# A change to a kernel

A Trainium2 kernel in raw Bass. Each change is traced through the code before it is run; then its result is given, and at the end why.

## The inputs

From the reference program:

~~~python
kernel_name = 'mk_gnn_preln_d4_gnn_r8_75f967'
~~~

The reference program's inputs, by name, type and shape:

~~~text
x: float32 [12500, 128]
src: int32 [200000]
dst: int32 [200000]
edge_attr_16: float32 [200000, 16]
edge_attr_6: float32 [200000, 6]
edge_type_8: int32 [200000]
L0_gnn_Wq: float32 [128, 128]
L0_gnn_bq: float32 [128]
L0_gnn_Wk: float32 [128, 128]
L0_gnn_bk: float32 [128]
L0_gnn_Wv: float32 [128, 128]
L0_gnn_bv: float32 [128]
L0_gnn_Ws: float32 [128, 128]
L0_gnn_bs: float32 [128]
L0_gnn_Wg: float32 [384, 1]
L0_gnn_bg: float32 [1]
L0_gnn_gamma: float32 [128]
L0_gnn_beta: float32 [128]
L0_gnn_alpha: float32 []
L1_gnn_weight: float32 [8, 128, 128]
L1_gnn_self_weight: float32 [128, 128]
L2_gnn_W_edge: float32 [16, 128]
L2_gnn_b_edge: float32 [128]
L2_gnn_W1: float32 [128, 256]
L2_gnn_b1: float32 [256]
L2_gnn_gamma: float32 [256]
L2_gnn_beta: float32 [256]
L2_gnn_W2: float32 [256, 128]
L2_gnn_b2: float32 [128]
L3_gnn_W: float32 [128, 128]
L3_gnn_b: float32 [128]
L3_gnn_We: float32 [6, 128]
L3_gnn_be: float32 [128]
~~~

## The kernel

This version passes the check below. Parts that the changes do not touch are left out, as marked.

~~~python
from contextlib import ExitStack
import numpy as np
import concourse.bass as bass
from concourse import mybir
from concourse.alu_op_type import AluOpType as ALU
P = 128
F = 128
N = 12500
E = 200000
R = 8
H = 4
D = F // H
D1 = D + 1
HD = H * D1
W = -(-N // P)
NP = W * P
ET = -(-E // P)
LAST = N - (W - 1) * P
GT = 4
RING = 8
NREC = 4
RG = 4
BT = RG * GT
TILES = -(-(ET * P + W * (P - 1)) // P)
GROUPS = -(-TILES // BT) * RG
NT = GROUPS * GT
BLOCKS = NT // BT
CH = 32
CHUNKS = -(-ET // CH)
QUARTERS = 4
# ... lines 31 to 37 stand in the diff
IDX, IDX8, LOC, TYP, ONE, ATT = range(6)
CD = ATT + 6
CS = ATT + 16
NONE = -1.0e30
EPS = 1e-5
F32, BF16, I32, I16 = mybir.dt.float32, mybir.dt.bfloat16, mybir.dt.int32, mybir.dt.int16
ACT = mybir.ActivationFunctionType
AX = mybir.AxisListType.X
SIDES = ("dst", "src")
FAR = {"dst": "src", "src": "dst"}
COLS = {"dst": CD, "src": CS}
def wide(ap, n):
    return ap.unsqueeze(2).to_broadcast([ap.shape[0], ap.shape[1], n])
def over(ap, m):
    return ap.unsqueeze(1).to_broadcast([ap.shape[0], m, ap.shape[1]])
def row_of(ap):
    return ap.rearrange("(a n) -> a n", a=1)
def windows_of(e, win, first, n):
    return e.bass.values_load_multi_w_load_instructions(win[0:1, first:first + n], engines=[e.engine],
                                                        min_val=0, max_val=W, skip_runtime_bounds_check_because=
                                                        "each is a sum of W comparisons, each 0 or 1")[1]
class Kernel:
    pass
def build_program(nc, a, out):
    ctx = ExitStack()
    with ctx:
        k = Kernel()
        k.nc, k.a, k.out = nc, a, out
        k.sem = lambda name: ctx.enter_context(nc.semaphore(name))
        k.sb = lambda name, shape, dt=F32: ctx.enter_context(nc.sbuf_tensor(name, shape, dt))
        dram = lambda name, shape: nc.dram_tensor(name, shape, F32).ap()
        k.rec = {"dst": dram("rec_dst", [P, NT, CD]), "src": dram("rec_src", [P, NT, CS])}
        k.raw_src = dram("raw_src", [P, ET, CS])
# ... lines 71 to 73 left out
        k.kept = dram("kept_rows", [P, W, 2 * F])
        k.hidden = dram("hidden", [P, 2, NP])
        k.banks = ctx.enter_context(nc.psum_tensor("banks", [P, 8, 512], F32))
        k.psum = [k.banks[:, i, :] for i in range(8)]
        k.totals = k.banks[:, 0:2, :].rearrange("p b n -> p (b n)")[:, 0:(W + 1) * R].rearrange("p (w r) -> p w r", r=R)
        k.win = {"dst": k.sb("win_dst", [1, NT], I32), "src": k.sb("win_src", [1, NT], I32)}
        k.row_src = k.sb("row_src", [P, ET], I32)
        k.s_rec = [k.sem(f"s_rec{i}") for i in range(NREC)]
        k.rec_base = 0
        k.s_ring = [k.sem(f"s_ring{i}") for i in range(RING)]
        k.ring_base = 0
        k.s_store = [k.sem(f"s_store{i}") for i in range(4)]
        k.store_base = [0] * 4
        k.s_mark, k.s_product, k.s_sum = k.sem("s_mark"), k.sem("s_product"), k.sem("s_sum")
        k.s_weigh, k.s_flat, k.s_look, k.s_turn = (k.sem(f"s_{n}") for n in ("weigh", "flat", "look", "turn"))
        k.passes = k.relations = 0
        k.s_var, k.s_std, k.s_norm, k.s_h = (k.sem(f"s_{n}") for n in ("var", "std", "norm", "h"))
# ... lines 91 to 96 stand in the diff
        part = lambda n: k.acc_flat[:, 0:(W + 1) * n].rearrange("p (w n) -> p w n", n=n)
# ... lines 98 to 106 stand in the diff
        gine_tables(k)
        sum_pass(k, "src", k.acc17, 17)
        gine_end(k)
        sum_pass(k, "dst", k.acc7, 7)
        edge_conv_end(k)
def scratch(k, ctx, phase):
    return lambda name, shape, dt=F32: ctx.enter_context(k.nc.sbuf_tensor(f"{name}_{phase}", shape, dt))
def constants(k):
    k.col_i = k.sb("col_i", [P, P], I32)
    k.col = k.sb("col", [P, P])
# ... lines 117 to 120 left out
    k.before = k.sb("before", [P, P])
    s_made, s_cast = k.sem("s_made"), k.sem("s_cast")
    def gpsimd(e):
        e.iota(k.col_i[:, :], [[1, P]], base=0, channel_multiplier=0).then_inc(s_made, 1)
        e.memset(k.ones[:, :], 1.0).then_inc(s_made, 1)
        e.memset(k.ident[:, :], 0.0).then_inc(s_made, 1)
        e.wait_ge(s_made, 3)
        e.affine_select(out=k.ident[:, :], in_=k.ident[:, :], compare_op=ALU.not_equal, fill=1.0, base=0,
                        pattern=[[-1, P]], channel_multiplier=1).then_inc(s_made, 1)
        e.affine_select(out=k.before[:, :], in_=k.ones[:, :], compare_op=ALU.is_ge, fill=0.0, base=-1,
                        pattern=[[1, P]], channel_multiplier=-1).then_inc(s_made, 1)
    def vector(e):
        e.wait_ge(s_made, 5)
        e.tensor_copy(k.col[:, :], k.col_i[:, :]).then_inc(s_cast, 1)
        e.tensor_copy(k.ident_b[:, :], k.ident[:, :]).then_inc(s_cast, 1)
        e.wait_ge(s_cast, 2)
        e.tensor_scalar(k.none4[:, :, :], over(k.ident_b[:, :], H), NONE, None, ALU.mult).then_inc(s_cast, 1)
# ... lines 138 to 140 left out
def sort_steps():
    first, done = CHUNKS * 3 // 10, 0
    span = CHUNKS - first
    for j in range(CHUNKS):
        yield "dst", j
        if j < first:
            continue
        for m in range(CHUNKS * (j - first) // span, CHUNKS * (j + 1 - first) // span):
            yield "src", m
        for w in range(done, W * (j + 1 - first) // span):
            yield "window", w
        done = W * (j + 1 - first) // span
def chunk(j):
# ... lines 154 to 159 stand in the diff
    a = k.a
    with ExitStack() as ctx:
        sb = scratch(k, ctx, "sort")
        typ_i = sb("typ_i", [P, ET], I32)
        typ = sb("typ", [P, ET])
        node = {s: sb(f"node_{s}", [P, ET], I32) for s in SIDES}
        idx8 = {s: sb(f"idx8_{s}", [P, ET], I32) for s in SIDES}
        loc = {s: sb(f"loc_{s}", [P, ET]) for s in SIDES}
        row = {"dst": sb("row_dst", [P, ET], I32), "src": k.row_src}
        tmp_i = sb("tmp_i", [P, ET], I32)
        win = {s: sb(f"win_{s}", [P, ET], BF16) for s in SIDES}
        hit = sb("hit", [P, 2, ET], BF16)
        slot = sb("slot", [P, ET])
        mark = sb("mark", [P, 5, QN], BF16)
        before_b = sb("before_b", [P, P], BF16)
# ... lines 175 to 183 stand in the diff
        base = sb("base", [W, 1])
        end_col = sb("end_col", [W, 1])
        step_i = sb("step_i", [W, NT], I32)
        passed = sb("passed", [W, NT])
# ... lines 188 to 193 stand in the diff
        stats = sb("stats", [P, 2, C7, 6])
# ... lines 195 to 206 stand in the diff
        s_out = {s: [k.sem(f"s_out_{s}{i}") for i in range(2)] for s in SIDES}
        s_x = [k.sem(f"s_x{i}") for i in range(2)]
        s_ht, s_tr, s_mm, s_qv, s_kept = (k.sem(f"s_{n}") for n in ("ht", "tr", "mm", "qv", "kept"))
        s_kstore = [k.sem(f"s_kstore{i}") for i in range(4)]
        attr = {"src": a["edge_attr_16"].rearrange("(p t) c -> p t c", p=P), "dst": a["edge_attr_6"].rearrange("(p t) c -> p t c", p=P)}
        x_rows = a["x"].rearrange("(w p) f -> p w f", p=P)
        qv_rows = k.table_qv.rearrange("(w p) f -> w p f", p=P)
        flat_dst = k.rec["dst"].rearrange("p t c -> (p t) c")
        at = {}
        chunks = W // C7
        units = [(q, w) for q in range(QUARTERS) for w in range(W)]
        U = len(units)
        AHEAD = 3
        def ranks(e):
            n = 0
            def then(i):
                nonlocal n
                n += 1
                i.then_inc(s_rank, 1)
            def follow():
                e.wait_ge(s_rank, n)
            def columns(s):
                follow()
                then(e.tensor_scalar(tmp_i[:, :], node[s][:, :], 7, None, ALU.arith_shift_right))
                follow()
                then(e.tensor_copy(win[s][:, :], tmp_i[:, :]))
                follow()
# ... lines 234 to 238 left out
            for i, s in enumerate(SIDES):
# ... lines 240 to 257 left out
                for q in range(QUARTERS):
                    c, m = quarter(q)
                    follow()
                    seen = k.psum[q][0:W, 0:m]
# ... lines 262 to 287 left out
                for g in range(GROUPS3):
                    for q in range(QUARTERS):
                        m = quarter(q)[1]
                        e.wait_ge(s_placed, (i * GROUPS3 + g) * QUARTERS + q + 1)
                        e.tensor_copy(packed[:, g, q, 0:m], k.psum[q][:, 0:m]).then_inc(s_packed, 1)
                def marked(u):
# ... lines 294 to 297 left out
                    e.tensor_scalar(mark[:, (i * U + u) % 5, 0:m], win[s][:, c:c + m], float(w), None, ALU.is_equal).then_inc(s_begun, 1)
                for u in range(AHEAD):
                    marked(u)
                for u, (q, w) in enumerate(units):
# ... lines 302 to 307 left out
                    e.copy_predicated(slot[:, c:c + m], mark[:, (i * U + u) % 5, 0:m].bitcast(I16), k.psum[4 + u % 4][:, 0:m]).then_inc(s_slot, 1)
                    if w < W - 1:
                        continue
                    to = row[s][:, c:c + m]
                    e.wait_ge(s_slot, i * U + u + 1)
                    then(e.tensor_copy(to, slot[:, c:c + m]))
                    follow()
                    then(e.tensor_scalar(tmp_i[:, c:c + m], to, 7, None, ALU.arith_shift_right))
                    follow()
                    then(e.tensor_scalar(to, to, P - 1, None, ALU.bitwise_and))
                    follow()
                    e.scalar_tensor_tensor(out=to, in0=to, scalar=float(NT), in1=tmp_i[:, c:c + m],
# ... lines 320 to 326 stand in the diff
                for j, c in enumerate(range(0, NT, 512)):
                    m = min(512, NT - c)
# ... lines 329 to 334 stand in the diff
                if kind != "window":
                    continue
                c, i = divmod(w, C7)
                if i == 0:
                    e.wait_ge(s_x[c % 2], 16 * (c // 2 + 1))
# ... lines 340 to 350 stand in the diff
                if i:
                    e.wait_ge(s_rank, at["windows", SIDES[0]])
                for w in range(W):
                    e.wait_ge(s_hit, i * W + w + 1)
                    for q in range(QUARTERS):
# ... lines 356 to 358 left out
                    t.then_inc(s_counted, 1)
                e.wait_ge(s_rank, at["tiles", s])
# ... lines 361 to 363 left out
                e.wait_ge(s_rank, at["parts", s])
                for g in range(GROUPS3):
                    for q in range(QUARTERS):
                        c, m = quarter(q)
                        if g:
                            e.wait_ge(s_packed, (i * GROUPS3 + g - 1) * QUARTERS + q + 1)
# ... lines 370 to 372 left out
                        t.then_inc(s_placed, 1)
                for u, (q, w) in enumerate(units):
                    c, m = quarter(q)
                    g, j = divmod(w, W3)
                    if u == 0:
                        e.wait_ge(s_packed, (i + 1) * GROUPS3 * QUARTERS)
# ... lines 379 to 384 left out
                for j, c in enumerate(range(0, NT, 512)):
                    m = min(512, NT - c)
                    e.wait_ge(s_rank, at["passed", s])
                    e.matmul(k.psum[j][0:1, 0:m], k.ones[0:W, 0:1], passed[:, c:c + m], start=True, stop=True).then_inc(s_passed, 1)
            e.wait_ge(s_rank, at["windows", "src"])
            for w in range(W):
# ... lines 391 to 398 left out
                if w >= 4:
                    e.wait_ge(s_qv, w - 3)
                    e.wait_ge(s_kept, w - 3)
# ... lines 402 to 407 stand in the diff
                e.wait_ge(s_staged1, 2)
                e.wait_ge(s_rank, at["columns"])
            if j >= 2:
                e.wait_ge(s_out[s][b], scattered(j - 2) if s == "dst" else 16 * (j // 2))
            to = stage[s]
            e.copy(to[:, b, 0:n, IDX].bitcast(I32), node[FAR[s]][:, c:c + n])
            e.copy(to[:, b, 0:n, IDX8].bitcast(I32), idx8[s][:, c:c + n])
            e.copy(to[:, b, 0:n, LOC], loc[s][:, c:c + n])
            e.copy(to[:, b, 0:n, TYP], typ[:, c:c + n])
            e.wait_ge(s_att[s][b], 16 * (j // 2 + 1))
            e.copy(to[:, b, 0:n, ATT:], att[s][:, b, 0:n, :]).then_inc(s_staged[s], 1)
        def scalar(e):
            for kind, j in sort_steps():
# ... lines 421 to 441 left out
                e.copy(kept[:, s, F:2 * F], bank[:, 3 * F:4 * F]).then_inc(s_kept, 1)
        def gpsimd(e):
            e.memset(one_col[:, :], 0.0).then_inc(s_steps, 1)
            e.memset(spread_f[:, :], 0.0).then_inc(s_steps, 1)
            e.memset(triple_f[:, :], 1.0).then_inc(s_steps, 1)
            e.wait_ge(s_steps, 3)
            e.memset(one_col[:, W - 1:W], 1.0).then_inc(s_shapes, 1)
            e.affine_select(out=spread_f[:, :], in_=spread_f[:, :], compare_op=ALU.not_equal, fill=1.0, base=2,
                            pattern=[[-1, 3 * P]], channel_multiplier=3).then_inc(s_shapes, 1)
            e.affine_select(out=triple_f[:, :], in_=triple_f[:, :], compare_op=ALU.is_ge, fill=0.0, base=0,
                            pattern=[[-3, W3 + 1]], channel_multiplier=1).then_inc(s_shapes, 1)
            e.wait_ge(s_shapes, 3)
            e.affine_select(out=triple_f[:, :], in_=triple_f[:, :], compare_op=ALU.is_ge, fill=0.0, base=2,
                            pattern=[[3, W3 + 1]], channel_multiplier=-1).then_inc(s_shapes, 1)
            for i, s in enumerate(SIDES):
                e.memset(blank[s][:, :, :], 0.0).then_inc(s_blank, 1)
# ... lines 458 to 463 stand in the diff
            for j in range(CHUNKS):
                b, c, n = chunk(j)
                e.wait_ge(s_staged["dst"], j + 1)
                e.wait_ge(s_row, (c + n - 1) // QN + 1)
                for i in range(n):
                    e.indirect_dma_start(out=flat_dst, out_offset=bass.IndirectOffsetOnAxis(ap=row["dst"][:, c + i:c + i + 1], axis=0),
                                         in_=stage["dst"][:, b, i, :], in_offset=None).then_inc(s_out["dst"][b], 16)
# ... lines 471 to 476 left out
        def sync(e):
            e.dma_start(node["src"][:, :], a["src"].rearrange("(p t) -> p t", p=P)).then_inc(s_in, 16)
            e.dma_start(node["dst"][:, :], a["dst"].rearrange("(p t) -> p t", p=P)).then_inc(s_in, 16)
            e.dma_start(typ_i[:, :], a["edge_type_8"].rearrange("(p t) -> p t", p=P)).then_inc(s_in, 16)
# ... lines 481 to 483 left out
            for i, s in enumerate(SIDES):
                e.wait_ge(s_blank, 2 * i + 2)
                for b in range(BLOCKS):
                    e.dma_start(k.rec[s][:, b * BT:(b + 1) * BT, :], blank[s][:, :, :]).then_inc(s_fill[s], 16)
            for kind, j in sort_steps():
                if kind == "window":
# ... lines 490 to 495 left out
                    e.dma_start(qv_rows[j], qv[:, s, :]).then_inc(k.s_store[s], 16)
# ... lines 497 to 538 left out
class Stream:
    def __init__(self, k, s, recs, far=None):
        self.k, self.rec, self.recs, self.far = k, k.rec[s], recs, far
        self.rec_base, self.ring_base = k.rec_base, k.ring_base
    def load(self, e, c):
        e.dma_start(self.recs[:, c % NREC, :, :], self.rec[:, c * BT:(c + 1) * BT, :]).then_inc(self.k.s_rec[c % NREC], 16)
    def loaded(self, g):
        c = g // RG
        return self.k.s_rec[c % NREC], self.rec_base + 16 * (c // NREC + 1)
    def gather(self, e, g, table, column):
        for t in range(GT):
            index = self.rows(g, column, column + 1)[:, t, :].bitcast(I32)
            e.indirect_dma_start(out=self.far[:, g % RING, t, :], out_offset=None, in_=table,
                                 in_offset=bass.IndirectOffsetOnAxis(ap=index, axis=0)).then_inc(self.k.s_ring[g % RING], 16)
    def gathered(self, g):
        return self.k.s_ring[g % RING], self.ring_base + 16 * GT * (g // RING + 1)
    def rows(self, g, lo, hi):
        t = g % RG * GT
        return self.recs[:, g // RG % NREC, t:t + GT, lo:hi]
    def close(self):
        self.k.rec_base += 16 * (BLOCKS // NREC)
        if self.far is not None:
            self.k.ring_base += 16 * GT * (GROUPS // RING)
# ... lines 562 to 565 left out
def attention_pass(k):
    keys, acc, col = k.x, k.sums, k.col
    top = k.sb("top", [P, W + 1, H])
    with ExitStack() as ctx:
        sb = scratch(k, ctx, "att")
        st = Stream(k, "dst", sb("recs", [P, NREC, BT, CD]), sb("far", [P, RING, GT, 2 * F]))
        win = k.win["dst"]
        hot = sb("hot", [P, 8, GT, P], BF16)
# ... lines 574 to 582 left out
        new_top = sb("new_top", [P, 2, GT, H])
        drop = sb("drop", [P, 4, GT, H])
        over_top = sb("over_top", [P, 2, GT * H])
# ... lines 586 to 592 stand in the diff
        top_rows = k.psum[3][:, 256:256 + GT * H]
        spread = k.banks[:, 4:4 + GT, :]
        flat_src = k.rec["src"].rearrange("p t c -> (p t) c")
        names = ("hot", "chill", "widen", "weight", "fade", "turned", "key", "spread", "top_row", "turn", "mixed_sum", "tops", "acc",
                 "score", "below", "reduce", "mix", "away", "clear", "keys")
        s_hot, s_chill, s_widen, s_weight, s_fade, s_flat, s_key, s_spread, s_top_row, s_turn, s_product, s_top, s_sum, \
# ... lines 599 to 608 stand in the diff
            for c in range(BLOCKS):
# ... lines 610 to 620 stand in the diff
            e.memset(k.acc_flat[:, :], 0.0).then_inc(s_clear, 1)
            e.memset(keys[:, W, :], 0.0).then_inc(s_clear, 1)
            for g in range(GROUPS):
                if g % RG == 0:
                    e.wait_ge(*st.loaded(g))
# ... lines 626 to 639 stand in the diff
                e.wait_ge(s_placed[c % NREC], placed(c))
        def scalar(e):
            for g5, g3, g1 in steps((5, 3, 1)):
                if g5 is not None:
                    e.wait_ge(*st.loaded(g5))
                    if g5 >= 1:
                        e.wait_ge(s_hot, g5)
                    for t in range(GT):
                        i = e.activation(away[:, t, :], col[:, :], ACT.Abs, bias=st.rows(g5, LOC, LOC + 1)[:, t, :], scale=-1.0)
                    i.then_inc(s_away, 1)
                if g3 is not None:
# ... lines 651 to 653 left out
                    e.activation(cold[:, g3 % 2, :, :], hot[:, g3 % 8, :, :], ACT.Copy, bias=1.0, scale=-1.0).then_inc(s_chill, 1)
                if g5 is not None:
# ... lines 656 to 658 left out
                    e.activation(hot[:, g5 % 8, :, :], away[:, :, :], ACT.Relu, bias=k.ones[:, 0:1], scale=-1.0).then_inc(s_hot, 1)
                if g1 is not None:
# ... lines 661 to 663 left out
                    e.copy(hot_f[:, g1 % 2, :, :], hot[:, g1 % 8, :, :]).then_inc(s_widen, 1)
# ... lines 665 to 674 left out
        def tensor(e):
# ... lines 676 to 692 left out
            for g5, g4, g2, g1 in steps((5, 4, 2, 1)):
                if g4 is not None:
                    at = windows_of(e, win, g4 * GT, GT)
# ... lines 696 to 731 left out
        def vector(e):
            at = {}
            e.wait_ge(s_clear, 3)
            def running_top(g, t):
# ... lines 736 to 740 left out
                mine = top[:, bass.ds(at[g][t], 1), :].rearrange("p a h -> p (a h)")
# ... lines 742 to 745 left out
            def fade_sum(g, t):
# ... lines 747 to 749 left out
                mine = acc[:, bass.ds(at[g][t], 1), 0:HD].rearrange("p a (h d) -> p (a h) d", h=H)
# ... lines 751 to 753 left out
            def gather_up(g, t):
                if t == 0:
                    e.wait_ge(s_product, g + 1)
                mine = acc[:, bass.ds(at[g][t], 1), :].rearrange("p a c -> p (a c)")
# ... lines 758 to 764 left out
            for g4, g3, g2, g1, g0 in steps((4, 3, 2, 1, 0)):
# ... lines 766 to 795 left out
                if g3 is not None:
                    e.wait_ge(s_score, 4 * g3 + 3)
                    e.tensor_tensor(s_lo[:, g3 % 2, :], score[:, g3 % 4, :], s_hi[:, g3 % 2, :], ALU.subtract).then_inc(s_score, 1)
                if g0 is not None:
                    fade_sum(g0, 2)
                if g1 is not None:
                    e.wait_ge(s_top_row, g1 + 1)
                    e.tensor_tensor(over_top[:, g1 % 2, :], score[:, g1 % 4, :], top_rows, ALU.subtract).then_inc(s_below, 1)
# ... lines 804 to 809 left out
                if g1 is not None:
# ... lines 811 to 814 left out
                    e.tensor_tensor(mixed[g1 % 2][:, :, :, 0:D], st.far[:, g1 % RING, :, F:2 * F].rearrange("p t (h d) -> p t h d", h=H),
                                    mixed[g1 % 2][:, :, :, D:D1].to_broadcast([P, GT, H, D]), ALU.mult).then_inc(s_mix, 1)
# ... lines 817 to 820 left out
                if g4 is not None:
                    e.wait_ge(s_key, g4 + 1)
                    e.wait_ge(*st.gathered(g4))
                    if g4 >= 1:
                        e.wait_ge(s_score, 4 * (g4 - 1) + 2)
                    e.tensor_tensor(qk[:, :, :], st.far[:, g4 % RING, :, 0:F], key_rows, ALU.mult).then_inc(s_score, 1)
        with k.nc.Block() as block:
            block.sync(sync)
            block.gpsimd(gpsimd)
            block.scalar(scalar)
# ... lines 831 to 885 stand in the diff
        agg, tmp, tmp2 = sb("agg", [P, C7, F]), sb("tmp", [P, C7, F]), sb("tmp2", [P, C7, F])
        den = sb("den", [P, C7, H])
        z = sb("z", [P, 2, C7])
        stats_a, moments_a = sb("stats_a", [P, C7, 6]), sb("moments_a", [P, C7, 2])
# ... lines 890 to 898 stand in the diff
        every = lambda name, n: row_of(a[name]).to_broadcast([P, n])
        sums = k.sums[:, :, 0:HD].rearrange("p w (h d) -> p w h d", h=H)
        xw_rows = k.table_xw.rearrange("(w p r) f -> w p (r f)", p=P, r=R)
        chunks = W // C7
        cnt = k.inverse[:, 0:W, :]
        turns = {}
        def chained(i):
            k.chain += 1
            i.then_inc(k.s_chain, 1)
        def follow(e):
            e.wait_ge(k.s_chain, k.chain)
        def attention_end(e):
            chained(e.tensor_tensor(w_skip[:, :], wg[:, 0, :], wg[:, 2, :], ALU.add))
            chained(e.tensor_tensor(w_agg[:, :], wg[:, 1, :], wg[:, 2, :], ALU.subtract))
            for c in range(chunks):
# ... lines 914 to 935 left out
                e.tensor_tensor(tmp[:, :, :], s, agg[:, :, :], ALU.subtract).then_inc(s_used, 1)
# ... lines 937 to 960 left out
                chained(e.scalar_tensor_tensor(out=tmp[:, :, :], in0=tmp[:, :, :], scalar=0.0, in1=tmp2[:, :, :],
                                               op0=ALU.max, op1=ALU.add))
                follow(e)
                chained(e.tensor_tensor(x, x, tmp[:, :, :], ALU.add))
                yield
            follow(e)
        base = k.rows
        def vector(e):
            e.wait_ge(s_par, 16 * 6)
# ... lines 970 to 975 stand in the diff
            follow(e)
            chained(e.reciprocal(cnt, cnt))
            follow(e)
            chained(e.tensor_tensor(cnt, cnt, seen[:, :, :], ALU.mult))
            chained(e.memset(k.inverse3[:, W, :, :], 0.0))
            follow(e)
            for i in range(3):
                chained(e.tensor_copy(k.inverse3[:, 0:W, i, :], cnt))
                follow(e)
                if i < 2:
                    chained(e.tensor_tensor(cnt, cnt, k.inverse3[:, 0:W, i, :], ALU.subtract))
                    follow(e)
            def norm_rows(c):
                follow(e)
                if c >= 1:
                    e.wait_ge(k.s_h, base + (c - 1) * C7)
# ... lines 992 to 995 left out
            for w in range(W):
# ... lines 997 to 1002 left out
                e.tensor_copy(xw[:, s, 0:4 * F], k.psum[2 + b]).then_inc(s_lo, 1)
# ... lines 1004 to 1007 left out
        def scalar(e):
# ... lines 1009 to 1025 left out
            part = 0
# ... lines 1027 to 1040 left out
            for w in range(W):
# ... lines 1042 to 1049 left out
                e.copy(xw[:, s, 4 * F:8 * F], k.psum[4 + b]).then_inc(s_hi, 1)
                ended(1)
        def tensor(e):
            def turn(w):
                e.wait_ge(k.s_h, base + w + 1)
                if w >= 2:
                    e.wait_ge(s_ht, w - 1)
                e.transpose(k.psum[w % 2][:, 0:P], h[:, w % 2, :], k.ident[:, :]).then_inc(s_tr, 1)
            turn(0)
            for w in range(W):
                b = w % 2
                if w + 1 < W:
                    turn(w + 1)
                if not w:
                    e.wait_ge(s_rest, 32)
                e.wait_ge(s_ht, w + 1)
                if w >= 2:
                    e.wait_ge(s_lo, w - 1)
                e.matmul(k.psum[2 + b], ht[:, b, :], wr[:, 0:4, :].rearrange("p r f -> p (r f)"), start=True, stop=True)
                if w >= 2:
                    e.wait_ge(s_hi, w - 1)
                e.matmul(k.psum[4 + b], ht[:, b, :], wr[:, 4:8, :].rearrange("p r f -> p (r f)"), start=True, stop=True)
# ... lines 1072 to 1078 stand in the diff
            e.dma_start(alpha[:, :], every("L0_gnn_alpha", 1)).then_inc(s_par, 16)
            e.dma_start(gamma[:, :], every("L0_gnn_gamma", F)).then_inc(s_par, 16)
            e.dma_start(beta[:, :], every("L0_gnn_beta", F)).then_inc(s_par, 16)
            e.dma_start(wr[:, :, :], a["L1_gnn_weight"].rearrange("r i o -> i r o")).then_inc(s_rest, 16)
            e.dma_start(ws[:, :], a["L1_gnn_self_weight"]).then_inc(s_rest, 16)
            def fetch(c):
                if c >= 2:
                    e.wait_ge(s_used, c - 1)
                e.dma_start(skip[:, c % 2, :, :], k.kept[:, c * C7:(c + 1) * C7, F:2 * F]).then_inc(s_skip[c % 2], 16)
# ... lines 1088 to 1090 left out
            for w in range(W):
                e.wait_ge(s_lo, w + 1)
                e.wait_ge(s_hi, w + 1)
                e.dma_start(xw_rows[w], xw[:, w % 4, :]).then_inc(k.s_store[w % 4], 16)
                c = w // C7 + 3
                if w % C7 == 2 and c < chunks:
                    fetch(c)
            for s in range(4):
# ... lines 1099 to 1104 stand in the diff
        k.rows += W
        for s in range(4):
            k.store_base[s] += 16 * len(range(s, W, 4))
def relation_pass(k, side):
    with ExitStack() as ctx:
        sb = scratch(k, ctx, f"rel_{side}")
        st = Stream(k, side, sb("recs", [P, NREC, BT, COLS[side]]), sb("far", [P, RING, GT, F]))
        win, acc = k.win[side], k.acc
        hot = sb("hot", [P, 4, GT, P], BF16)
        kind = sb("kind", [P, 4, GT, R])
        hot_t = sb("hot_t", [P, 4, GT, P], BF16)
        part = sb("part", [P, 2, GT, 3, R])
# ... lines 1117 to 1120 left out
        sums = [k.psum[i].rearrange("p (t f) -> p t f", t=GT) for i in (4, 5, 6, 7)]
        p0, q0 = k.passes * GROUPS, k.relations * GROUPS
        def sync(e):
            for c in range(BLOCKS):
                if c >= NREC:
                    e.wait_ge(k.s_mark, p0 + (c - NREC + 1) * RG)
                    e.wait_ge(*st.gathered((c - NREC + 1) * RG - 1))
                st.load(e, c)
        def gpsimd(e):
            for g in range(GROUPS):
                if g % RG == 0:
                    e.wait_ge(*st.loaded(g))
                if g >= RING:
                    e.wait_ge(k.s_product, p0 + g - RING + 1)
                st.gather(e, g, k.table_xw, IDX8)
# ... lines 1136 to 1141 left out
        def tensor(e):
            for g3, g2, g0 in steps((3, 2, 0)):
# ... lines 1144 to 1151 left out
                if g2 is not None:
                    at = windows_of(e, win, g2 * GT, GT)
# ... lines 1154 to 1167 left out
        def vector(e):
            for g3, g1, g0 in steps((3, 1, 0)):
# ... lines 1170 to 1188 left out
                if g0 is not None:
                    at = windows_of(e, win, g0 * GT, GT)
# ... lines 1191 to 1209 left out
def gine_tables(k):
    with ExitStack() as ctx:
        sb = scratch(k, ctx, "gine_tables")
# ... lines 1213 to 1216 left out
        def vector(e):
            for c in range(chunks):
                mine = k.x[:, c * C7:(c + 1) * C7, :]
                e.tensor_tensor(mine, mine, k.acc[:, c * C7:(c + 1) * C7, :], ALU.add).then_inc(s_add, 1)
            e.wait_ge(s_add, chunks)
            e.memset(k.acc17[:, :, F:F + 17], 0.0).then_inc(s_add, 1)
            e.wait_ge(s_add, chunks + 1)
            e.memset(k.acc17[:, 0:W, F:F + 1], 1.0)
            e.memset(k.acc17[:, 0:W, F + 1:F + 2], 4.0)
            e.memset(k.acc17[:, W, 0:F], 0.0)
            for c in range(chunks):
                b = c % 2
                if c >= 2:
                    e.wait_ge(k.s_h, h0 + (c - 1) * C7)
                normalize(k, e, k.x[:, c * C7:(c + 1) * C7, :], stats[:, b, :, :], moments[:, b, :, :], C7, norms + c)
                e.wait_ge(k.s_h, h0 + (c + 1) * C7)
                e.tensor_copy(k.acc17[:, c * C7:(c + 1) * C7, 0:F], h[:, b, :, :]).then_inc(s_copy, 1)
# ... lines 1234 to 1240 left out
        def sync(e):
            for c in range(chunks):
                e.wait_ge(k.s_h, h0 + (c + 1) * C7)
                e.dma_start(rows[:, c * C7:(c + 1) * C7, :], h[:, c % 2, :, :]).then_inc(s_out[c % 2], 16)
            for b in range(2):
                e.wait_ge(s_out[b], 16 * len(range(b, chunks, 2)))
# ... lines 1247 to 1252 left out
def sum_pass(k, side, acc, extra):
    n_all = F + extra
    with ExitStack() as ctx:
        sb = scratch(k, ctx, f"sum_{side}")
        st = Stream(k, side, sb("recs", [P, NREC, BT, COLS[side]]), sb("far", [P, RING, GT, F]))
        hot = sb("hot", [P, RING, GT, P])
        win, p0 = k.win[side], k.passes * GROUPS
        def bank(g, t):
            at = t % 2 * n_all
            return k.psum[g % 4 * 2 + t // 2][:, at:at + n_all]
        def sync(e):
            for c in range(BLOCKS):
                if c >= NREC:
                    e.wait_ge(k.s_product, p0 + (c - NREC + 1) * RG)
                st.load(e, c)
        def gpsimd(e):
            for g in range(GROUPS):
                if g % RG == 0:
                    e.wait_ge(*st.loaded(g))
                if g >= RING:
                    e.wait_ge(k.s_product, p0 + g - RING + 1)
                st.gather(e, g, k.table_h, IDX)
        def tensor(e):
            for g in range(GROUPS):
                e.wait_ge(k.s_mark, p0 + g + 1)
                e.wait_ge(*st.gathered(g))
                if g >= 4:
                    e.wait_ge(k.s_sum, GT * (p0 + g - 3))
                b = g % RING
                for t in range(GT):
                    e.matmul(bank(g, t)[:, 0:F], hot[:, b, t, :], st.far[:, b, t, :], start=True, stop=True)
                    i = e.matmul(bank(g, t)[:, F:n_all], hot[:, b, t, :], st.rows(g, ONE, ONE + extra)[:, t, :], start=True, stop=True)
                i.then_inc(k.s_product, 1)
        def vector(e):
            for g3, g0 in steps((3, 0)):
                if g3 is not None:
                    e.wait_ge(*st.loaded(g3))
                    if g3 >= RING:
                        e.wait_ge(k.s_product, p0 + g3 - RING + 1)
                    e.tensor_tensor(hot[:, g3 % RING, :, :], over(k.col[:, :], GT), st.rows(g3, LOC, LOC + 1).to_broadcast([P, GT, P]),
                                    ALU.is_equal).then_inc(k.s_mark, 1)
                if g0 is not None:
                    at = windows_of(e, win, g0 * GT, GT)
                    e.wait_ge(k.s_product, p0 + g0 + 1)
                    for t in range(GT):
                        e.wait_ge(k.s_sum, GT * (p0 + g0) + t)
                        e.tensor_tensor(acc[:, bass.ds(at[t], 1), :], bank(g0, t).unsqueeze(1), acc[:, bass.ds(at[t], 1), :],
                                        ALU.add).then_inc(k.s_sum, 1)
# ... lines 1301 to 1309 left out
def gine_end(k):
    a = k.a
    with ExitStack() as ctx:
        sb = scratch(k, ctx, "gine_end")
# ... lines 1314 to 1330 left out
        first = lambda j: h0 + G4 * j
# ... lines 1332 to 1467 left out
        sb = scratch(k, ctx, "conv_end")
# ... lines 1469 to 1475 left out
        def sync(e):
            e.dma_start(wc[0:1, :], row_of(a["L3_gnn_b"])).then_inc(s_par, 16)
            e.dma_start(wc[1:7, :], a["L3_gnn_We"]).then_inc(s_par, 16)
            e.dma_start(be[:, :], row_of(a["L3_gnn_be"])).then_inc(s_par, 16)
            e.dma_start(w3[:, :], a["L3_gnn_W"]).then_inc(s_par, 16)
            for j, (w0, n) in enumerate(WIN4):
                e.wait_ge(s_sum, j + 1)
                e.dma_start(out[:, w0:w0 + n, :], rows[:, j % 2, 0:n, :]).then_inc(s_out[j % 2], 16)
            for b in range(2):
                e.wait_ge(s_out[b], 16 * len(range(b, len(WIN4), 2)))
# ... lines 1486 to 1518 left out
        def vector(e):
            e.wait_ge(s_par, 4 * 16)
            e.tensor_tensor(wc[0:1, :], wc[0:1, :], be[:, :], ALU.add).then_inc(s_bias, 1)
            for j, (w0, n) in enumerate(WIN4):
                b, m = j % 2, n * P
                e.wait_ge(s_lin, j + 1)
                if j >= 2:
                    e.wait_ge(s_out[b], 16 * (j // 2))
                e.scalar_tensor_tensor(out=rows[:, b, 0:n, :], in0=k.psum[4 + b][:, 0:m].rearrange("p (n f) -> p n f", f=F), scalar=0.0,
                                       in1=k.x[:, w0:w0 + n, :], op0=ALU.max, op1=ALU.add).then_inc(s_sum, 1)
# ... lines 1529 to 1555 left out
~~~

## The check

Each version is built for the chip and then run in the instruction-level simulator with its race detector on. The run must end, and the outputs must be finite and agree with the reference within bounds. A version can fail by a data race, a semaphore race, a deadlock, NaN or inf, wrong values, a read of memory that it has not written, or a refusal by the build. The simulator fills memory that was never written with NaN and refuses most reads of bytes that still belong to an earlier tile.

## Change 1, to the kernel above

~~~diff
--- before.py
+++ after.py
@@ -31,7 +31,15 @@
 QN = -(-ET // QUARTERS)
 W3 = P // 3
 GROUPS3 = -(-W // W3)
-MOVES = -(-ET // BT)
+MOVE = 12
+MOVES = BLOCKS
+LATER = ET - MOVES * MOVE
+assert LATER > 0
+KC = -(-ET // W)
+KG = -(-KC // 4)
+K2 = R // 2
+FIELD = 4096
+assert KC * P < FIELD
 C7 = 7
 G4 = 4
 WIN4 = [(w, min(G4, W - w)) for w in range(0, W, G4)]
@@ -91,6 +99,7 @@
         k.s_chain = k.sem("s_chain")
         k.chain = 0
         k.norms = k.rows = 0
+        k.inverse = k.sb("inverse", [P, W + 1, R])
         constants(k)
         sort_edges(k)
         k.acc_flat = k.sb("acc", [P, (W + 1) * (F + 17)])
@@ -98,9 +107,7 @@
         k.acc, k.acc17, k.acc7 = part(F), part(F + 17), part(F + 7)
         k.sums = part(HD + R)
         k.x = k.sb("x", [P, W + 1, F])
-        k.inverse = k.sb("inverse", [P, W + 1, R])
         attention_pass(k)
-        count_edges(k)
         attention_to_relation(k)
         relation_pass(k, "dst")
         relation_pass(k, "src")
@@ -154,6 +161,9 @@
     return j % 2, j * CH, min(CH, ET - j * CH)
 def scattered(j):
     return 16 * sum(chunk(i)[2] for i in range(j % 2, j + 1, 2))
+def fours(w):
+    end = min((w + 1) * KC, ET)
+    return [range(c, min(c + 4, end)) for c in range(w * KC, end, 4)]
 def quarter(q):
     return q * QN, min(QN, ET - q * QN)
 def sort_edges(k):
@@ -175,9 +185,11 @@
         one_col = sb("one_col", [P, 2 * W - 1], BF16)
         spread_f, triple_f = sb("spread_f", [W, 3 * P]), sb("triple_f", [P, W3 + 1])
         spread, triple = sb("spread", [W, 3 * P], BF16), sb("triple", [P, W3 + 1], BF16)
-        begin = sb("begin", [W, ET])
-        part = sb("part", [W, 3, ET], BF16)
-        packed = sb("packed", [P, GROUPS3, QUARTERS, QN], BF16)
+        over_part, over_packed = sb("over_part", [P, 3 * ET // 2 + 1]), sb("over_packed", [P, GROUPS3 * QUARTERS * QN // 2])
+        begun = sb("begun", [P, ET])
+        begin = begun[0:W, :]
+        part = over_part[0:W, :].bitcast(BF16)[:, 0:3 * ET].rearrange("w (j t) -> w j t", j=3)
+        packed = over_packed[:, :].bitcast(BF16).rearrange("p (g q n) -> p g q n", g=GROUPS3, q=QUARTERS)
         total = sb("total", [W, 1])
         tiles_i = sb("tiles_i", [W, 1], I32)
         tiles = sb("tiles", [W, 1])
@@ -188,6 +200,13 @@
         blank = {s: sb(f"blank_{s}", [P, BT, COLS[s]]) for s in SIDES}
         att = {s: sb(f"att_{s}", [P, 2, CH, COLS[s] - ATT]) for s in SIDES}
         stage = {s: sb(f"stage_{s}", [P, 2, CH, COLS[s]]) for s in SIDES}
+        pair_i = sb("pair_i", [P, W * K2], I32)
+        pair, place = sb("pair", [P, W * K2], BF16), sb("place", [P, P], BF16)
+        key, worth = begun, slot
+        at_place = sb("at_place", [P, 3, 4, P], BF16)
+        at_pair = sb("at_pair", [P, 3, 4, W * K2], BF16)
+        counted = sb("counted", [P, W * K2], I32)
+        first_kind, second_kind = sb("first_kind", [P, W * K2], I32), sb("second_kind", [P, W * K2], I32)
         w4 = sb("w4", [P, 4, F])
         b4 = sb("b4", [1, 4, F])
         xin = sb("xin", [P, 2, C7, F])
@@ -195,12 +214,13 @@
         moments = sb("moments", [P, 2, C7, 2])
         h = sb("h", [P, 2, F])
         ht = sb("ht", [P, 2, F])
-        qv = sb("qv", [P, 4, 2 * F])
-        kept = sb("kept", [P, 4, 2 * F])
+        qv = over_part[:, 0:4 * 2 * F].rearrange("p (s f) -> p s f", s=4)
+        kept = over_packed[:, 0:4 * 2 * F].rearrange("p (s f) -> p s f", s=4)
         s_in, s_w4 = k.sem("s_in"), k.sem("s_w4")
         s_blank, s_fill, s_steps, s_staged1 = k.sem("s_blank"), {s: k.sem(f"s_fill_{s}") for s in SIDES}, k.sem("s_steps"), k.sem("s_stage_ones")
         s_rank, s_base, s_passed, s_shapes = k.sem("s_rank"), k.sem("s_base"), k.sem("s_passed"), k.sem("s_shapes")
         s_hit, s_counted, s_placed, s_packed = k.sem("s_hit"), k.sem("s_counted"), k.sem("s_placed"), k.sem("s_packed")
+        s_kind, s_kinds, s_tally = k.sem("s_kind"), k.sem("s_kinds"), k.sem("s_tally")
         s_unit, s_begun, s_slot, s_row = k.sem("s_unit"), k.sem("s_begun"), k.sem("s_slot"), k.sem("s_row")
         s_att = {s: [k.sem(f"s_att_{s}{i}") for i in range(2)] for s in SIDES}
         s_staged = {s: k.sem(f"s_staged_{s}") for s in SIDES}
@@ -320,7 +340,7 @@
                                            op0=ALU.mult, op1=ALU.add).then_inc(s_row, 1)
                 e.wait_ge(s_row, QUARTERS * (i + 1))
                 if not i:
-                    e.wait_ge(s_steps, 4)
+                    e.wait_ge(s_steps, 6)
                 follow()
                 then(e.tensor_scalar(passed[:, :], step_i[:, :], end_col[:, 0:1], None, ALU.is_ge))
                 at["passed", s] = n
@@ -329,6 +349,40 @@
                     e.wait_ge(s_passed, j + 1 + i * -(-NT // 512))
                     then(e.tensor_copy(k.win[s][:, c:c + m], k.psum[j][0:1, 0:m]))
                 at["windows", s] = n
+            follow()
+            then(e.tensor_scalar(tmp_i[:, :], typ_i[:, :], 1, None, ALU.arith_shift_right))
+            follow()
+            then(e.scalar_tensor_tensor(out=key[:, :], in0=win["src"][:, :], scalar=float(K2), in1=tmp_i[:, :], op0=ALU.mult, op1=ALU.add))
+            follow()
+            then(e.tensor_scalar(key[:, :], key[:, :], float(W * K2 // 2), None, ALU.subtract))
+            then(e.tensor_scalar(tmp_i[:, :], typ_i[:, :], 1, None, ALU.bitwise_and))
+            follow()
+            then(e.tensor_scalar(worth[:, :], tmp_i[:, :], float(FIELD - 1), 1.0, ALU.mult, ALU.add))
+            then(e.tensor_copy(pair[:, :], pair_i[:, :]))
+            then(e.tensor_copy(place[:, :], k.col[:, :]))
+            follow()
+        def kinds_of(e, w):
+            for j, four in enumerate(fours(w)):
+                n, b = KG * w + j, (KG * w + j) % 3
+                if n >= 3:
+                    e.wait_ge(s_kinds, n - 2)
+                for t, c in enumerate(four):
+                    e.tensor_scalar(at_place[:, b, t, :], place[:, :], loc["src"][:, c:c + 1], None, ALU.is_equal)
+                    i = e.tensor_scalar(at_pair[:, b, t, :], pair[:, :], key[:, c:c + 1], worth[:, c:c + 1], ALU.is_equal, ALU.mult)
+                i.then_inc(s_kind, 1)
+        def tally(e, w):
+            n = 5 * w
+            e.wait_ge(s_kinds, KG * w + len(fours(w)))
+            if w:
+                e.wait_ge(s_tally, n)
+            e.tensor_copy(counted[:, :], k.psum[6 + w % 2][:, 0:W * K2]).then_inc(s_tally, 1)
+            e.wait_ge(s_tally, n + 1)
+            e.tensor_scalar(first_kind[:, :], counted[:, :], FIELD - 1, None, ALU.bitwise_and).then_inc(s_tally, 1)
+            e.tensor_scalar(second_kind[:, :], counted[:, :], 12, None, ALU.arith_shift_right).then_inc(s_tally, 1)
+            for i, one in enumerate((first_kind, second_kind)):
+                mine = k.inverse[:, 0:W, :].rearrange("p w (a i) -> p (w a) i", i=2)[:, :, i]
+                e.wait_ge(s_tally, n + 2 + i)
+                e.tensor_tensor(mine, mine, one[:, :], ALU.add).then_inc(s_tally, 1)
         def vector(e):
             ranks(e)
             for kind, w in sort_steps():
@@ -340,11 +394,15 @@
                     if c >= 2:
                         e.wait_ge(k.s_h, (c - 1) * C7)
                     normalize(k, e, xin[:, c % 2, :, :], stats[:, c % 2, :, :], moments[:, c % 2, :, :], C7, c)
+                kinds_of(e, w)
+                if w:
+                    tally(e, w - 1)
                 s = w % 4
                 e.wait_ge(s_mm, w + 1)
                 if w >= 4:
                     e.wait_ge(k.s_store[s], 16 * (w // 4))
                 e.tensor_copy(qv[:, s, :], k.psum[2 + s][:, 0:2 * F]).then_inc(s_qv, 1)
+            tally(e, W - 1)
         def tensor(e):
             e.wait_ge(s_shapes, 4)
             for i, s in enumerate(SIDES):
@@ -402,6 +460,15 @@
                 e.wait_ge(s_ht, w + 1)
                 e.matmul(bank[:, :], ht[:, b, :], w4[:, :, :].rearrange("p a f -> p (a f)"), start=True, stop=False)
                 e.matmul(bank[:, :], k.ones[0:1, :], b4[:, :, :].rearrange("p a f -> p (a f)"), start=False, stop=True).then_inc(s_mm, 1)
+                for j, four in enumerate(fours(w)):
+                    n = KG * w + j
+                    e.wait_ge(s_kind, n + 1)
+                    if w >= 2 and not j:
+                        e.wait_ge(s_tally, 5 * (w - 2) + 1)
+                    for t, c in enumerate(four):
+                        i = e.matmul(k.psum[6 + w % 2][:, 0:W * K2], at_place[:, n % 3, t, :], at_pair[:, n % 3, t, :],
+                                     start=(c == w * KC), stop=(c == min((w + 1) * KC, ET) - 1))
+                    i.then_inc(s_kinds, 1)
         def staged(e, s, j):
             b, c, n = chunk(j)
             if j == 0:
@@ -458,6 +525,8 @@
                 e.wait_ge(s_blank, 2 * i + 1)
                 e.memset(blank[s][:, :, LOC:LOC + 1], -1.0).then_inc(s_blank, 1)
             e.iota(step_i[:, :], [[1, NT]], base=0, channel_multiplier=0).then_inc(s_steps, 1)
+            e.iota(pair_i[:, :], [[1, W * K2]], base=-W * K2 // 2, channel_multiplier=0).then_inc(s_steps, 1)
+            e.memset(k.inverse[:, :, :], 0.0).then_inc(s_steps, 1)
             for s in SIDES:
                 e.memset(stage[s][:, :, :, :], 1.0).then_inc(s_staged1, 1)
             e.wait_ge(s_fill["dst"], 16 * BLOCKS)
@@ -586,7 +655,7 @@
         mix = sb("mix", [P, 2, GT, HD + R])
         mixed = [mix[:, b, :, 0:HD].rearrange("p t (h d) -> p t h d", h=H) for b in (0, 1)]
         away = sb("away", [P, GT, P], BF16)
-        moved = sb("moved", [P, NREC, BT, CS])
+        moved = sb("moved", [P, NREC, MOVE, CS])
         sums = [k.psum[t // 2][:, t % 2 * (HD + R):(t % 2 + 1) * (HD + R)] for t in range(GT)]
         key_rows = k.psum[2][:, :].rearrange("p (t f) -> p t f", t=GT)
         turned = k.psum[3][:, 0:256].bitcast(BF16).rearrange("p (t n) -> p t n", t=GT)
@@ -599,10 +668,8 @@
             s_score, s_below, s_reduce, s_mix, s_away, s_clear, s_keys = (k.sem(f"s_a_{n}") for n in names)
         s_moved = [k.sem(f"s_moved{i}") for i in range(NREC)]
         s_placed = [k.sem(f"s_placed{i}") for i in range(NREC)]
-        def columns(c):
-            return min(BT, ET - c * BT)
         def placed(c):
-            return 16 * sum(columns(i) for i in range(c % NREC, c + 1, NREC))
+            return 16 * MOVE * (c // NREC + 1)
         def sync(e):
             e.wait_ge(s_clear, 3)
             e.dma_start(keys[:, 0:W, :], k.kept[:, :, 0:F]).then_inc(s_keys, 16)
@@ -610,11 +677,10 @@
                 if c >= NREC:
                     e.wait_ge(s_sum, 2 * GT * (c - NREC + 1) * RG)
                 st.load(e, c)
-                if c < MOVES:
-                    b, n = c % NREC, columns(c)
-                    if c >= NREC:
-                        e.wait_ge(s_placed[b], placed(c - NREC))
-                    e.dma_start(moved[:, b, 0:n, :], k.raw_src[:, c * BT:c * BT + n, :]).then_inc(s_moved[b], 16)
+                b = c % NREC
+                if c >= NREC:
+                    e.wait_ge(s_placed[b], placed(c - NREC))
+                e.dma_start(moved[:, b, :, :], k.raw_src[:, c * MOVE:(c + 1) * MOVE, :]).then_inc(s_moved[b], 16)
             e.wait_ge(s_keys, 16)
         def gpsimd(e):
             e.memset(top[:, :, :], NONE).then_inc(s_clear, 1)
@@ -626,14 +692,12 @@
                 if g >= RING:
                     e.wait_ge(s_mix, g - RING + 1)
                 st.gather(e, g, k.table_qv, IDX)
-                c, first = g // RG, g % RG * GT
-                if c >= MOVES:
-                    continue
+                c, first = g // RG, g % RG * (MOVE // RG)
                 b = c % NREC
                 if first == 0:
                     e.wait_ge(s_moved[b], 16 * (c // NREC + 1))
-                for i in range(first, min(first + GT, columns(c))):
-                    t = c * BT + i
+                for i in range(first, first + MOVE // RG):
+                    t = c * MOVE + i
                     e.indirect_dma_start(out=flat_src, out_offset=bass.IndirectOffsetOnAxis(ap=k.row_src[:, t:t + 1], axis=0),
                                          in_=moved[:, b, i, :], in_offset=None).then_inc(s_placed[b], 16)
             for c in range(MOVES - NREC, MOVES):
@@ -831,55 +895,13 @@
             block.tensor(tensor)
             block.vector(vector)
         st.close()
-def count_edges(k):
-    with ExitStack() as ctx:
-        sb = scratch(k, ctx, "count")
-        st = Stream(k, "src", sb("recs", [P, NREC, BT, CS]))
-        zero = sb("zero", [P, 512], BF16)
-        hot = sb("hot", [P, NREC, BT, P], BF16)
-        kind = sb("kind", [P, NREC, BT, R], BF16)
-        s_zero, s_marked, s_counted, s_total = (k.sem(f"s_c_{n}") for n in ("zero", "marked", "counted", "total"))
-        def sync(e):
-            for c in range(BLOCKS):
-                if c >= NREC:
-                    e.wait_ge(s_counted, c - NREC + 1)
-                st.load(e, c)
-        def vector(e):
-            e.memset(zero[:, :], 0.0).then_inc(s_zero, 1)
-            for c in range(BLOCKS):
-                b = c % NREC
-                e.wait_ge(*st.loaded(c * RG))
-                if c >= NREC:
-                    e.wait_ge(s_counted, c - NREC + 1)
-                e.tensor_tensor(kind[:, b, :, :], over(k.col[:, 0:R], BT), st.recs[:, b, :, TYP:TYP + 1].to_broadcast([P, BT, R]),
-                                ALU.is_equal).then_inc(s_marked, 1)
-                e.tensor_tensor(hot[:, b, :, :], over(k.col[:, :], BT), st.recs[:, b, :, LOC:LOC + 1].to_broadcast([P, BT, P]),
-                                ALU.is_equal).then_inc(s_marked, 1)
-            e.wait_ge(s_counted, BLOCKS)
-            e.tensor_tensor(k.inverse[:, 0:W, :], k.totals[:, 0:W, :], k.sums[:, 0:W, HD:], ALU.add).then_inc(s_total, 1)
-        def tensor(e):
-            e.wait_ge(s_zero, 1)
-            for i in range(2):
-                e.matmul(k.psum[i], zero[:, 0:P], zero[:, :], start=True, stop=True)
-            for c in range(BLOCKS):
-                at = windows_of(e, k.win["src"], c * BT, BT)
-                e.wait_ge(s_marked, 2 * (c + 1))
-                for t in range(BT):
-                    i = e.matmul(k.totals[:, bass.ds(at[t], 1), :].rearrange("p a r -> p (a r)"), hot[:, c % NREC, t, :],
-                                 kind[:, c % NREC, t, :], start=False, stop=True, skip_group_check=True)
-                i.then_inc(s_counted, 1)
-        with k.nc.Block() as block:
-            block.sync(sync)
-            block.vector(vector)
-            block.tensor(tensor)
-        st.close()
 def attention_to_relation(k):
     a = k.a
     k.inverse3 = k.sb("inverse3", [P, W + 1, 3, R], BF16)
     with ExitStack() as ctx:
         sb = scratch(k, ctx, "rel_tables")
         wg = sb("wg", [P, 3, F])
-        w_skip, w_agg = sb("w_skip", [P, F]), sb("w_agg", [P, F])
+        w_skip, w_agg = wg[:, 0, :], wg[:, 1, :]
         bg, alpha = sb("bg", [P, 1]), sb("alpha", [P, 1])
         gamma, beta = sb("gamma", [P, F]), sb("beta", [P, F])
         skip = sb("skip", [P, 2, C7, F])
@@ -890,9 +912,12 @@
         wr = sb("wr", [P, R, F])
         ws = sb("ws", [P, F])
         stats, moments = sb("stats", [P, C7, 6]), sb("moments", [P, 2, C7, 2])
-        seen = sb("seen", [P, W, R])
         h, ht = sb("h", [P, 2, F]), sb("ht", [P, 2, F])
         xw = sb("xw", [P, 4, R * F])
+        seen = xw[:, 3, 0:W * R].rearrange("p (w r) -> p w r", r=R)
+        moved = sb("moved", [P, LATER, CS])
+        s_moved, s_placed = k.sem("s_r_moved"), k.sem("s_r_placed")
+        flat_src = k.rec["src"].rearrange("p t c -> (p t) c")
         s_par, s_rest, s_z, s_gate, s_used = (k.sem(f"s_r_{n}") for n in ("par", "rest", "z", "gate", "used"))
         s_skip = [k.sem(f"s_r_skip{i}") for i in range(2)]
         s_tr, s_ht, s_mm, s_lo, s_hi, s_own = (k.sem(f"s_r_{n}") for n in ("tr", "ht", "mm", "lo", "hi", "own"))
@@ -970,6 +995,8 @@
             end = attention_end(e)
             for _ in range(C7 + 2):
                 next(end)
+            chained(e.tensor_tensor(cnt, cnt, k.sums[:, 0:W, HD:], ALU.add))
+            follow(e)
             chained(e.tensor_scalar(seen[:, :, :], cnt, 0.0, None, ALU.is_gt))
             follow(e)
             chained(e.tensor_scalar(cnt, cnt, 1.0, None, ALU.max))
@@ -1072,7 +1099,15 @@
                 if w >= 2:
                     e.wait_ge(s_own, w - 1)
                 e.matmul(k.psum[6 + b][:, 0:F], ht[:, b, :], ws[:, :], start=True, stop=True).then_inc(s_mm, 1)
+        def gpsimd(e):
+            e.wait_ge(s_moved, 16)
+            for i in range(LATER):
+                t = ET - LATER + i
+                e.indirect_dma_start(out=flat_src, out_offset=bass.IndirectOffsetOnAxis(ap=k.row_src[:, t:t + 1], axis=0),
+                                     in_=moved[:, i, :], in_offset=None).then_inc(s_placed, 16)
+            e.wait_ge(s_placed, 16 * LATER)
         def sync(e):
+            e.dma_start(moved[:, :, :], k.raw_src[:, ET - LATER:ET, :]).then_inc(s_moved, 16)
             e.dma_start(k.x[:, 0:W, :], a["x"].rearrange("(w p) f -> p w f", p=P)).then_inc(s_par, 16)
             e.dma_start(wg[:, :, :].rearrange("p a f -> p (a f)"), a["L0_gnn_Wg"].rearrange("n a -> a n").to_broadcast([P, 3 * F])).then_inc(s_par, 16)
             e.dma_start(bg[:, :], every("L0_gnn_bg", 1)).then_inc(s_par, 16)
@@ -1099,6 +1134,7 @@
                 e.wait_ge(k.s_store[s], k.store_base[s] + 16 * len(range(s, W, 4)))
         with k.nc.Block() as block:
             block.vector(vector)
+            block.gpsimd(gpsimd)
             block.scalar(scalar)
             block.tensor(tensor)
             block.sync(sync)
~~~

### Trace

**1. The hunks in order.**
- Constants: MOVE 12, MOVES = BLOCKS, LATER, KC, KG, K2, FIELD.
- `k.inverse` is allocated before `constants`, and the `count_edges` call goes.
- `fours(w)` is new.
- `begin`/`key` share `begun`, `part`/`qv` share `over_part`, `packed`/`kept` share `over_packed`, `worth` is `slot`.
- New sort buffers `pair_i` to `second_kind`; semaphores `s_kind`, `s_kinds`, `s_tally`.
- Vector: `s_steps` wait of 6, key setup, `kinds_of`, `tally`. Tensor: counting matmuls in banks 6 and 7. Pool: iota and memset.
- Attention: `moved` has 12 columns, every block moves.
- `count_edges` is removed; `w_skip`, `w_agg`, `seen` become aliases.
- Relation tables: LATER columns loaded and scattered, destination counts added, gpsimd joins the block.

**2. Constants.** W=98, ET=1563, TILES=1661, GROUPS=416, NT=1664, BLOCKS=104. LATER=1563-1248=315. KC=16, KG=4, K2=4, and 16*128=2048<4096. `fours(0)` is 0..15 in four groups; `fours(50)` is 800..815; `fours(97)` is 1552..1562 in groups of 4, 4, 3. Group numbers run 0..390 without a gap, as only the last window is short.

**3. Exactness.** `pair_i` starts at (-392)//2=-196 and ends at 195. Is every value exact in bf16? Magnitudes stay below 256, so yes; `place` holds 0..127. `key` is fp32, 4*window + type//2 - 196. `worth` is 1 or 4096, both powers of two. A PSUM cell reaches at most 2048*4096=8388608, below 2^24. The low 12 bits give even types and the shift odd ones; `"p w (a i) -> p (w a) i"` puts i=0 on even types. A key at window 98 would be at least 196 and match no column.

**4. Key setup on Vector.** `tmp_i` was last read by the instruction carrying `s_row`, and `e.wait_ge(s_row, QUARTERS * (i + 1))` passed. `key` is written, `follow()`, then 196 is subtracted; the second `tmp_i` write comes after the `follow()` that completed its reader. `slot` was last read by a `then` copy, since followed. `s_steps`: three memsets, `step_i`, `pair_i`, inverse memset make 6, so `e.wait_ge(s_steps, 6)` covers both `pair_i` and `k.inverse`.

**5. Overlays.** `part` takes 4689 of 4690 bf16 elements; `packed` exactly 4692; `qv` and `kept` need 1024 fp32 of 2345 and 2346. Can `qv` overwrite `part` while TensorE reads it? The write follows `e.wait_ge(s_mm, w + 1)`, and that matmul is issued after all units. The Trainium skill's TensorE page says matmuls complete in program order. The scalar `kept` write reads the product bank; its waits are among lines left out, but they guarded the same bank read already. `begun` becomes `key` after the source units were consumed by Vector.

**6. Ring of three.** For group n, `e.wait_ge(s_kinds, n - 2)` means group n-3 is consumed; slot n%3 is the one it used. w=0, j=3: wait 1, slot 0. w=50, j=0: n=200, wait 198, slot 2. Last: n=390, wait 388, slot 0. Only the last `tensor_scalar` carries `s_kind`; VectorE is strict FIFO, so its completion covers the earlier ones.

**7. Is there a cycle?** Vector at window w, j=3 needs TensorE group 4w. TensorE reaches it after the window's product, which needs h (normalized before `kinds_of`), `s_qv`>=w-3 and `s_kept`>=w-3. The former unconditional `s_mm` wait in the same iteration already required that product to need nothing later from Vector. TensorE group 4w then needs `s_kind`>=4w+1, issued before Vector blocks. For w>=2 it also needs 5*(w-2)+1, given by `tally(w-2)` in iteration w-1. `tally(97)` waits 388+3=391, the final total. No cycle.

**8. Tally and PSUM.** Five increments per tally: copy, two fields, two adds. At w=0 the waits are 1, 2, 3; at w=1 they start at 5; w=97 starts at 485 and ends at 490. All come from Vector in order, so each threshold names one completion. Bank 6+w%2 is 392 fp32, inside 512. Could Vector read a bank TensorE writes? `tally(w-1)` reads the other parity, after all its groups; the same parity is rewritten only after its copy. Products use banks 2 to 5. Each window has one start in its bank, so no open group loses its bits. Earlier unit reads of banks 6 and 7 finish before `kinds_of(0)`.

**9. Attention moves.** Pool block c takes `first`=0,3,6,9 with three columns each, 12 increments of 16. Block 4 reloads slot 0 after 192; block 103 reaches columns 1236..1247, and the final waits expect 192*26=4992. Sync block c needs Pool block c-4, whose gathers wait for their own block's load and, from g=8 on, for `s_mix` of group g-8. No deadlock.

**10. Late scatter.** Columns 1248..1562 are loaded once, Pool waits `s_moved` 16, issues 315 scatters and waits 5040. Does anything read the source records before? With `count_edges` gone, the next reader is `relation_pass(k, "src")`, a later block. The removed stream took its own `close()` with it, so `rec_base` stays consistent.

**11. Counts and aliases in the relation tables.** `cnt + k.sums[:, 0:W, HD:]` replaces totals + sums. Can `acc`, which overlays `sums`, be overwritten first? The self-weight results wait on TensorE, which waits for h of this block, normalized after the add in Vector order. Lines 914 to 935 are left out and run nine yields earlier; later chunks still need `sums`. The in-place gate weights read `wg` 0 and 2, then 1 and 2, without crossing. `seen` occupies elements 0..783 of `xw` slot 3, where ScalarE writes from 512 at w=3; the product for w=3 waits `s_lo`>=2, incremented after the followed multiply by `seen`.

**12. Space in the relation tables, in bytes.** Persistent: windows 13312, row_src 6252, inverse 3168, printed constants 1536, hidden constants about 2304 with a bf16 `none4` (3328 if fp32), acc 57420, x 50688, top 1584, inverse3 4752: 141016. Scratch: wg 1536, small parameters 8, gamma/beta 1024, skip 7168, agg/tmp/tmp2 10752, den to moments_a 392, wr 4096, ws 512, stats/moments 280, h/ht 2048, xw 16384, moved 26460: 70660. Total 211676, or 212700 with fp32, against about 208 KiB. Tight, but it fits either way apart from unprinted padding.

**13. Space in sort.** Thirteen ET-wide 4-byte equivalents 81276; mark and before_b 4166; shapes about 2952; overlays 25016; step_i and passed 13312; record buffers 15872; counting buffers 19792; product inputs 13760; persistent about 26600. The sum is about 202750, with roughly 10 KB free.

**14. Weighing.** No fault is certain. The riskiest access is the late read of `k.sums[:, 0:W, HD:]`, closed by h being normalized only after that add. The remaining risk is the SBUF margin of about 100 to 1,200 bytes with constants partly unseen, then unseen lines of `attention_end`. The forecast is that the version passes.

Verdict before the run: it passes the check (chance of passing: 79 in 100).

### Result

The version passed the check. It also gave the right result on a Trainium2 chip.

## Why change 1 passed

A near version deadlocked:

~~~text
DeadlockException: Deadlock detected!
simulate(): machine quiescent with 31 timeline(s) still parked — deadlock:
  core 0 I-13962: parked on SemWait { wait: SyncWait { sync_type: semaphore, id: 126, ant_name: Some("s_h"), wait_mode: sem_ge_imm, wait_value: Some(1), wait_reg: None }, receive_overhead_ns: 29 }
  core 0 I-16902: parked on SemWait { wait: SyncWait { sync_type: semaphore, id: 123, ant_name: Some("s_var"), wait_mode: sem_ge_imm, wait_value: Some(1), wait_reg: None }, receive_overhead_ns: 8 }
[cut]
~~~

From that version to this one:

~~~diff
--- before.py
+++ after.py
@@ -389,7 +389,4 @@
                 if kind != "window":
                     continue
-                kinds_of(e, w)
-                if w:
-                    tally(e, w - 1)
                 c, i = divmod(w, C7)
                 if i == 0:
@@ -398,4 +395,7 @@
                         e.wait_ge(k.s_h, (c - 1) * C7)
                     normalize(k, e, xin[:, c % 2, :, :], stats[:, c % 2, :, :], moments[:, c % 2, :, :], C7, c)
+                kinds_of(e, w)
+                if w:
+                    tally(e, w - 1)
                 s = w % 4
                 e.wait_ge(s_mm, w + 1)
~~~

The easiest place to break was the first counting window on Vector. `kinds_of(e, 0)` makes four groups in a ring of three. At its fourth group, n=3, Vector stops at `e.wait_ge(s_kinds, n - 2)`, that is s_kinds >= 1. TensorE gives that increment only after the window's product, which waits on `s_ht`, and so on the transposed `h`, and so on the moments that Vector itself makes in `normalize`. In this version `normalize(k, e, xin[:, c % 2, :, :], ...)` stands before `kinds_of(e, w)`, so the moments for all C7 windows of the chunk are issued before Vector can block on `s_kinds`.

In the near version `kinds_of(e, w)` stood first. Vector stopped at window 0 with no normalization issued. The message fits: one instruction is parked on `s_var` >= 1 and another on `s_h` >= 1, the first values of both. `s_var` is likely raised by `normalize`, whose body is not printed. Vector's own parked wait is likely in the cut part.

The deciding rule comes from the code: an engine must issue what its consumer needs before it waits for that consumer. Between windows the loop stays open because `tally(e, w - 1)` supplies the 5 * (w - 1) + 1 that TensorE asks for at window w + 1.

The trace in hindsight. The forecast was right. Step 7 decided it: it traced TensorE's group 4w back to h "(normalized before `kinds_of`)", the very order that the near version reversed. Step 14 ranked the late read of `k.sums` as the riskiest access, although the near run broke at the order in step 7. Recounted and confirmed: 391 groups, 490 tally increments, 4992 and 5040 scatter counts, and 211676 or 212700 bytes against about 208 KiB. The pass settles the space doubt of steps 12 and 13, which rested partly on unprinted constants. It also settles for this check the unseen lines of `attention_end` in step 11 and the unseen scalar waits in step 5.

To carry over. When work with a short ring is inserted into an engine's loop, follow the ring's first blocking wait to the consumer and check that everything the consumer needs from the same engine is issued before that wait, in the first trip above all.
